# A change to a kernel

A Trainium2 kernel in raw Bass. Each change is traced through the code before it is run; then its result is given, and at the end why.

## The inputs

From the reference program:

~~~python
kernel_name = 'mk_flamingo_gated_d1_seqx_r4_4e5f4d'
~~~

The reference program's inputs, by name, type and shape:

~~~text
x: float32 [8, 256, 512]
ctx_2048: float32 [8, 256, 512]
mask_BxS2_bk0: bool [8, 256]
g_xattn: float32 [1]
g_ffn: float32 [1]
L0_ffn_w_router: float32 [8, 512]
L0_ffn_w_gate: float32 [8, 192, 512]
L0_ffn_w_up: float32 [8, 192, 512]
L0_ffn_w_down: float32 [8, 512, 192]
~~~

## The kernel

This version passes the check below. Parts that the changes do not touch are left out, as marked.

~~~python
import concourse.bass as bass
from concourse import mybir
from concourse.alu_op_type import AluOpType as ALU
from contextlib import ExitStack, nullcontext
B, S, D = 8, 256, 512
T = B * S
E, I = 8, 192
NTK = 16
NT = 39
NTP = 40
NF = 2 * T // 128
KC = 4
DW = 520
NB = 7
ROWS = T + 128 * NB
NU = 5 * E
NST = 8
SPLIT = [0, 1, 2] + [3] * 12 + [1]
EB = 4
NE = 4 * EB - 7
NEP = (NE + 3) // 4 * 4
NL = 32
NXT = 7
EPS = 1e-5
RB = 6
SIDES = [(2, 2, 5), (2, 2, 3), (1, 1, 2), (1, 1, 2), (2, 2, 2), (2, 2, 3), (1, 3, 4), (2, 1, 2)] + [(0, 0, 0)] * 31
AHEAD = 12
SCALE = float(D) ** -0.5
def flamingo(nc, x, ctxn, ctxt, mask, gates, wr, wgu, wd1, wd2, cst, cstb, out):
    fp32 = mybir.dt.float32
    f32r = mybir.dt.float32r
    bf16 = mybir.dt.bfloat16
    i32 = mybir.dt.int32
    u32 = mybir.dt.uint32
    ACT = mybir.ActivationFunctionType
    AX = mybir.AxisListType
    x2s = nc.dram_tensor("x2s", [T, DW], fp32, kind="Internal").ap()
    ctx = ExitStack()
    with ctx:
        def sb(name, shape, dt=fp32, where=None):
            return (where or ctx).enter_context(nc.sbuf_tensor(name, shape, dt))
        def pb(name):
            return ctx.enter_context(nc.psum_tensor(name, [128, 512], fp32))
        def sem(name):
            return ctx.enter_context(nc.semaphore(name))
        WGh = sb("WGh", [128, E, KC, 2 * I], f32r)
        WGl = sb("WGl", [128, E, KC, 2 * I], f32r)
        WD1h = sb("WD1h", [128, E, D], f32r)
        WD1l = sb("WD1l", [128, E, D], f32r)
        WD2 = sb("WD2", [128, E, D], f32r)
        WGhf = WGh[:].rearrange("p e k c -> p (e k c)")
        WGlf = WGl[:].rearrange("p e k c -> p (e k c)")
        CS = sb("CS", [128, 525])
        ident = CS[:, 0:128]
        io128 = CS[:, 128:256]
        tv = CS[:, 256:272]
        io8 = CS[:, 272:304].rearrange("p (i k e) -> p i k e", i=2, k=2)
        lte = CS[:, 320:336].rearrange("p (a e) -> p a e", a=2)
        lq = CS[:, 336:337]
        eq = CS[:, 337:338]
        rcol = CS[:, 338:339]
        eps2 = CS[:, 340:341]
        mhalf = CS[:, 341:342]
        io40 = CS[:, 342:382]
        padr = CS[:, 446:486]
        bit = CS[:, 486:516]
        euler = CS[:, 516:517]
        ones64 = CS[:, 382:446]
        CB = sb("CB", [128, 272], bf16)
        tri = CB[:, 0:128]
        onesb = CB[:, 128:256]
        idb = CB[:, 256:264]
        ebr = CB[:, 264:272]
        WR = sb("WR", [128, KC, E])
        rs1 = sb("rs1", [128, 16])
        rs2 = sb("rs2", [128, 16])
        nb1 = sb("nb1", [128, 16])
        nb2 = sb("nb2", [128, 16])
        mv1 = sb("mv1", [128, 16, 2])
        mv2 = sb("mv2", [128, 16, 2])
        st = sb("st", [128, 2, 6])
        nmx = sb("nmx", [128, 16])
        rsum = sb("rsum", [128, 16])
        rinv = sb("rinv", [128, 16])
        GB = sb("GB", [128, 10])
        comb = sb("comb", [128, 16, E])
        Rn = sb("Rn", [128, 9, E], bf16)
        Rt = sb("Rt", [128, E], bf16)
        MS = sb("MS", [128, 8, 2, E], bf16)
        ERE = sb("ERE", [1, NEP], i32)
        ERL = sb("ERL", [1, NL], i32)
        IXE = sb("IXE", [128, NEP], i32)
        IXI = sb("IXI", [128, NL], i32)
        IXG = sb("IXG", [128, NL], i32)
        TF = sb("TF", [1, 30])
        TW = sb("TW", [1, 30])
        TE = sb("TE", [1, NE - 1])
        TV = sb("TV", [1, NE - 1])
        TNE = sb("TNE", [1, 1], i32)
        TN = sb("TN", [1, 2], i32)
        LN = sb("LN", [1, 1], i32)
        lnf = sb("lnf", [1, 1])
        Y2 = sb("Y2", [128, 2, D])
        Y2T = sb("Y2T", [128, KC, 128])
        WS = sb("WS", [128, 2, 512])
        TA = sb("TA", [128, 4, 128], f32r)
        TB = sb("TB", [128, 4, 128], f32r)
        mrow = sb("mrow", [B, S], mybir.dt.uint8)
        mb = sb("mb", [128, S], bf16)
        gr = sb("gr", [B, 2])
        gt = sb("gt", [B, 2])
        va = sb("va", [B, 1])
        gv = sb("gv", [B, 10])
        mx = sb("mx", [128, 2, 8])
        ix = sb("ix", [128, 2, 8], u32)
        dd = sb("dd", [128, 2, 1])
        e2 = sb("e2", [128, 2, 1])
        den = sb("den", [128, 2, 1])
        cc = sb("cc", [128, 2, 2])
        OH = sb("OH", [128, 2, 2, E])
        pc = sb("pc", [128, 2, 2, E])
        pr = sb("pr", [128, 2, 2, E])
        sl = sb("sl", [128, 2, 2])
        Qi = sb("Qi", [128, 2, 2], i32)
        rr = sb("rr", [128, 2, 2])
        nti = sb("nti", [128, E], i32)
        ntf = sb("ntf", [128, E])
        pn = sb("pn", [128, 2, E])
        sv = sb("sv", [128, 2])
        bad = sb("bad", [128, 1])
        jq = sb("jq", [128, 1])
        lql = sb("lql", [128, 1])
        inc = sb("inc", [128, E])
        sel = sb("sel", [128, NL])
        selE = sb("selE", [128, NL, E], bf16)
        eq8 = lte[:, 1, :]
        Tsb = sb("Tsb", [128, 128])
        zz = Y2T[:, 0, 0:NL]
        EJ = sb("EJ", [128, NTP, E])
        cj8 = sb("cj8", [128, 2, E])
        cj = sb("cj", [128, 4])
        a = ExitStack()
        X = sb("X", [128, NXT, D], where=a)
        CT = sb("CT", [128, 2, KC, S], where=a)
        CX = sb("CX", [128, 2, 2, D], where=a)
        XL = sb("XL", [128, D], where=a)
        XLT = sb("XLT", [128, 2, KC, 128], where=a)
        P = sb("P", [128, 2, S], where=a)
        PT = sb("PT", [128, 2, 2, 128], where=a)
        mbf = P[0:B, 0, :]
        a.close()
        b_ = ExitStack()
        NX = 6
        XG = sb("XG", [128, NX, DW], where=b_)
        sb("past_x", [128, NXT * D - NX * DW], where=b_)
        XTh = sb("XTh", [128, 2, KC, 128], f32r, where=b_)
        XTl = sb("XTl", [128, 2, KC, 128], f32r, where=b_)
        SG = sb("SG", [128, 2, I], where=b_)
        H = sb("H", [128, 2, 256], where=b_)
        HTh = sb("HTh", [128, 2, 2, 128], f32r, where=b_)
        HTl = sb("HTl", [128, 2, 2, 128], f32r, where=b_)
        sb("past_cx", [128, 128], where=b_)
        YT = sb("YT", [128, 5, D], where=b_)
        b_.close()
        A0, A1, S0, S1, PO, PL, PC, PTB = [pb(n) for n in ("A0", "A1", "S0", "S1", "PO", "PL", "PC", "PTB")]
        SC = [S0, S1]
        def yt(j):
            return YT[:, j % NB, :] if j % NB < 5 else WS[:, j % NB - 5, :]
        def xg(j):
            return (j + 2) % NX
        s_c = sem("s_c")
        s_m = sem("s_m")
        s_cb2 = sem("s_cb2")
# ... lines 174 to 222 left out
        s_tsb = sem("s_tsb")
        s_ixpe = sem("s_ixpe")
        s_ixe = sem("s_ixe")
        s_ere = sem("s_ere")
        s_eje = sem("s_eje")
        s_inc = sem("s_inc")
        s_tne = sem("s_tne")
        s_ixp = sem("s_ixp")
        s_ixg = sem("s_ixg")
        s_ixi = sem("s_ixi")
        s_erp = sem("s_erp")
# ... lines 234 to 250 left out
        s_y = sem("s_y")
        s_add = [sem(f"s_add{i}") for i in range(NB)]
        block = ctx.enter_context(nc.Block())
        def part(u):
            return u // 5, (u % 5 if u < NU - 5 else (u - 1) % 5)
        def wunit(u):
            e, n = part(u)
            if n < 3:
                c = slice(1536 * e + 512 * n, 1536 * e + 512 * n + 512)
                return wgu[3 * e + n], WGlf[:, c].bitcast(fp32), WGhf[:, c], WGlf[:, c]
            if n == 4:
                return wd2[e], WS[:, e % 2, :], WD2[:, e, :], WD2[64:128, e, :]
            return wd1[e], WD1l[:, e, :].bitcast(fp32), WD1h[:, e, :], WD1l[:, e, :]
        def units(s):
            return range(*[min(NU, sum(SPLIT[:max(0, n)])) for n in (s, s + 1)])
        def rows(to, k):
            return to[k // 2 * S:(k // 2 + 1) * S, :].rearrange("(p i) d -> p i d", i=2)[:, k % 2, :]
        STEPS = NTK + 9
        def tiles_of(eng):
            eng.wait_ge(s_ln, 1)
            return eng.value_load(LN[0:1, 0:1], min_val=NF, max_val=NT)
        def lives(eng, n, j):
            return eng.If(n > j) if j >= NF else nullcontext()
        @block.sync
        def _(sp):
            def loadx(k):
                if k >= NXT:
                    sp.wait_ge(s_so[k % NXT], 16 * (k // NXT))
                    sp.wait_ge(s_y2, k - NXT + 1)
                sp.dma_start(X[:, k % NXT, :], x[k // 2][:, k % 2, :]).then_inc(s_x[k % NXT], 16)
            def loadct(b):
                if b >= 2:
                    sp.wait_ge(s_sc, 2 * (b - 1))
                sp.dma_start(CT[:, b % 2, :, :], ctxt[b]).then_inc(s_ct[b % 2], 16)
            def loadcx(b):
                if b >= 2:
                    sp.wait_ge(s_pv, 2 * (b - 1))
                sp.dma_start(CX[:, b % 2, :, :], ctxn[b]).then_inc(s_cx[b % 2], 16)
            def loadw(u):
                if u >= NST:
                    sp.wait_ge(s_wh, u - NST + 1)
                if part(u)[1] == 4 and u >= 10:
                    sp.wait_ge(s_wl, 5 * part(u)[0] - 5)
                sp.dma_start(wunit(u)[1], wunit(u)[0]).then_inc(s_ws[u % NST], 16)
# ... lines 295 to 325 left out
            live = tiles_of(sp)
            for i in range(NB):
                sp.wait_ge(s_add[i], 16 * ((NF + NB - 1 - i) // NB))
            for j in range(NF, NT):
                with lives(sp, live, j):
                    sp.wait_ge(s_add[j % NB], 16 * (j // NB + 1))
            for j in range(NT - NX, NT):
                with lives(sp, live, j - NX):
                    sp.wait_ge(s_g[j % NX], 16 * (j // NX + 1))
        @block.gpsimd
        def _(pool):
            pool.wait_ge(s_c, 16)
            last = [None]
            def settle():
                if last[0]:
                    pool.wait_ge(*last[0])
            def rstd(mv, k, rs, s_in, s_out):
                last[0] = (s_out, k + 1)
                pool.wait_ge(s_in, k + 1)
                pool.tensor_tensor(out=rs[:, k:k + 1], in0=mv[:, k, 1:2], in1=mhalf, op=ALU.pow).then_inc(s_out, 1)
            def lo(u):
                pool.wait_ge(s_wh, u + 1)
                _, raw, hi, low = wunit(u)
                half = part(u)[1] == 4
                p = slice(64, 128) if half else slice(0, 128)
                if half:
                    settle()
                pool.tensor_tensor(out=low, in0=raw[p], in1=hi[p].bitcast(fp32), op=ALU.subtract).then_inc(s_wl, 1)
                last[0] = (s_wl, u + 1)
                if half:
                    settle()
            def odds(b):
                pool.wait_ge(s_dd, b + 1)
                pool.wait_ge(s_cb, b)
                pool.tensor_tensor(out=e2[:, :, 0], in0=euler.to_broadcast([128, 2]), in1=dd[:, :, 0], op=ALU.pow)\
                    .then_inc(s_e2, 1)
            def gather(j):
                if j >= NX:
                    pool.wait_ge(s_tx, j - NX + 1)
                    pool.wait_ge(s_cj, j - NX + 1)
                rows, at = (x2s[0:EB * S, :], IXE[:, j:j + 1]) if j < NE else (x2s, IXG[:, j - NE:j - NE + 1])
                pool.indirect_dma_start(out=XG[:, xg(j), :], out_offset=None, in_=rows,
                                        in_offset=bass.IndirectOffsetOnAxis(ap=at, axis=0))\
                    .then_inc(s_g[j % NX], 16)
            def landed(n):
                for i in range(NB):
                    if (n + NB - 1 - i) // NB:
                        pool.wait_ge(s_add[i], 16 * ((n + NB - 1 - i) // NB))
            def stored(*tiles):
                pool.wait_ge(s_y2, max(tiles) + 1)
                for k in tiles:
                    pool.wait_ge(s_so[k % NXT], 16 * (k // NXT + 1))
            def fence(j):
                bits, i = (early, j - 1) if j < NE else (turns[(j - NE - 1) // 15], (j - NE - 1) % 15)
                with pool.If((bits & (1 << i)) != 0):
                    landed(j)
            rstd(mv1, 0, rs1, s_st1, s_rs1)
            rstd(mv1, 1, rs1, s_st1, s_rs1)
            for s in range(NTK + 1):
                for u in units(s - 1)[0:1]:
                    lo(u)
                if s == NTK:
                    pool.wait_ge(s_ixe, 1)
                    pool.wait_ge(s_sy[0], 16 * EB)
                    pool.wait_ge(s_sy[1], 16 * EB)
                    pool.wait_ge(s_scb[0], 16 * EB)
                    stored(9, 10)
                    gather(0)
                if 0 <= s - 3 < NTK:
                    rstd(mv2, s - 3, rs2, s_st2, s_rs2)
                for u in units(s - 1)[1:]:
                    lo(u)
                if s + 2 < NTK:
                    rstd(mv1, s + 2, rs1, s_st1, s_rs1)
            stored(11)
            gather(1)
            rstd(mv2, 14, rs2, s_st2, s_rs2)
            stored(12)
            gather(2)
            rstd(mv2, 15, rs2, s_st2, s_rs2)
            odds(6)
            stored(13)
            gather(3)
            pool.wait_ge(s_tne, 1)
            early = pool.value_load(TNE[0:1, 0:1], min_val=0, max_val=(1 << 13) - 1)
            stored(14, 15)
            for j in range(4, NX):
                gather(j)
            live = None
            for j in range(NT):
                with lives(pool, live, j):
                    if j == 1:
                        odds(7)
                    pool.wait_ge(s_y, j + 1)
                    if j == NE:
                        landed(j)
                    elif j:
                        fence(j)
                    to = IXE[:, j:j + 1] if j < NE else IXI[:, j - NE:j - NE + 1]
                    pool.indirect_dma_start(out=out, out_offset=bass.IndirectOffsetOnAxis(ap=to, axis=0),
                                            in_=yt(j), in_offset=None, compute_op=ALU.add)\
                        .then_inc(s_add[j % NB], 16)
                    if j == 0:
                        gather(NX)
                        gather(NX + 1)
                    if j + NX + 2 == NE:
                        pool.wait_ge(s_ixg, 1)
                        pool.wait_ge(s_sy[0], 16 * 8)
                        pool.wait_ge(s_sy[1], 16 * 8)
                        pool.wait_ge(s_scb[1], 16 * (B - EB))
                    if j + NX + 2 < NT:
                        gather(j + NX + 2)
                    if j == NE - 1:
                        pool.wait_ge(s_tn, 1)
                        pool.wait_ge(s_ixi, 1)
                        turns = [pool.value_load(TN[0:1, g:g + 1], min_val=0, max_val=(1 << 15) - 1)
                                 for g in range(2)]
                        live = tiles_of(pool)
        @block.scalar
        def _(act):
            def store_y2(k):
                act.wait_ge(s_y2, k + 1)
                act.dma_start(rows(x2s, k)[:, 0:D], Y2[:, k % 2, :]).then_inc(s_sy[k % 2], 16)
            def store_x2(k):
                act.wait_ge(s_x2, k + 1)
                act.dma_start(rows(out, k), X[:, k % NXT, :]).then_inc(s_so[k % NXT], 16)
            act.wait_ge(s_m, 32)
            act.activation(gt[:, :], gr[:, :], ACT.Tanh).then_inc(s_gt, 1)
            def ev1(k):
                act.wait_ge(s_t1, k + 1)
                if k >= 2:
                    act.wait_ge(s_sc, k - 1)
                act.activation(XLT[:, k % 2, :, :], A0[:, :].rearrange("p (k c) -> p k c", k=KC), ACT.Copy)\
                    .then_inc(s_xt, 1)
            def exp(k):
                act.wait_ge(s_mx, k + 1)
                if k >= 2:
                    act.wait_ge(s_tp, k - 1)
                act.activation(P[:, k % 2, :], SC[k % 2][:, 0:S], ACT.Exp, bias=nmx[:, k:k + 1], scale=SCALE,
                               accum_out=rsum[:, k:k + 1]).then_inc(s_ex, 1)
            def evp(k):
                act.wait_ge(s_tp, k + 1)
                if k >= 2:
                    act.wait_ge(s_pv, k - 1)
                act.activation(PT[:, k % 2, :, :], SC[k % 2][:, 256:512].rearrange("p (k c) -> p k c", k=2),
                               ACT.Copy).then_inc(s_pt, 1)
            def ev2(k):
                act.wait_ge(s_t2, k + 1)
                if k >= 1:
                    act.wait_ge(s_rt, k)
                act.activation(Y2T[:, :, :], A1[:, :].rearrange("p (k c) -> p k c", k=KC), ACT.Copy)\
                    .then_inc(s_y2t, 1)
            def xln(k):
                act.wait_ge(s_nb1, k + 1)
                if k:
                    act.wait_ge(s_t1, k)
                act.activation(XL[:, :], X[:, k % NXT, :], ACT.Identity, bias=nb1[:, k:k + 1],
                               scale=rs1[:, k:k + 1]).then_inc(s_xl, 1)
            def x2ln(k):
                act.wait_ge(s_nb2, k + 1)
                if k >= 2:
                    act.wait_ge(s_t2, k - 1)
                    act.wait_ge(s_sy[k % 2], 16 * (k // 2))
                act.activation(Y2[:, k % 2, :], X[:, k % NXT, :], ACT.Identity, bias=nb2[:, k:k + 1],
                               scale=rs2[:, k:k + 1]).then_inc(s_y2, 1)
            def hi(u):
                act.wait_ge(s_ws[u % NST], 16 * (u // NST + 1))
                act.activation(wunit(u)[2], wunit(u)[1], ACT.Copy).then_inc(s_wh, 1)
            def weigh(b):
                act.wait_ge(s_dd, b + 1)
                if b:
                    act.wait_ge(s_cb, b)
                act.activation(e2[:, :, :], dd[:, :, :], ACT.Exp).then_inc(s_e2, 1)
            def xhi(j):
                act.wait_ge(s_tx, j + 1)
                if j >= 2:
                    act.wait_ge(s_gu, j - 1)
                act.activation(XTh[:, j % 2, :, :], A0[:, :].rearrange("p (k c) -> p k c", k=KC),
                               ACT.Copy).then_inc(s_xh, 1)
            def silu(j):
                act.wait_ge(s_gu, j + 1)
                if j >= 2:
                    act.wait_ge(s_h, j - 1)
                act.activation(SG[:, j % 2, :], SC[j % 2][:, 0:I], ACT.Silu).then_inc(s_sg, 1)
            def hhi(j):
                act.wait_ge(s_th, j + 1)
                if j >= 2:
                    act.wait_ge(s_dn, j - 1)
                act.activation(HTh[:, j % 2, :, :], SC[j % 2][:, 0:256].rearrange("p (k c) -> p k c", k=2),
                               ACT.Copy).then_inc(s_hh, 1)
            def yev(j):
                act.wait_ge(s_dn, j + 1)
                act.wait_ge(s_cj, j + 1)
                if j >= NB:
                    act.wait_ge(s_add[j % NB], 16 * (j // NB))
                act.activation(yt(j), PO[:, :], ACT.Copy, scale=cj[:, j % 4:j % 4 + 1])\
                    .then_inc(s_y, 1)
# ... lines 523 to 553 left out
            for j in range(NT):
                with lives(act, live, j):
# ... lines 556 to 572 left out
                    if j == 7:
                        act.wait_ge(s_ejp, 1)
                        act.wait_ge(s_er, 1)
                        act.activation(EJ[:, NE:NT, :],
                                       PL[:, 64:64 + (NT - NE) * E].rearrange("p (j e) -> p j e", e=E), ACT.Copy,
                                       scale=GB[:, 8:9]).then_inc(s_ej, 1)
            for j in range(NF, NT + 1):
# ... lines 580 to 582 left out
        def _(dve):
            chain = [0]
            def link(ins):
                chain[0] += 1
                ins.then_inc(s_d, 1)
                dve.wait_ge(s_d, chain[0])
            dve.memset(MS[:, :, :, :], 0.0).then_inc(s_ms0, 1)
            dve.memset(Rn[:, 0, :], 0.0).then_inc(s_rn, 1)
            dve.memset(mb[:, :], 0.0)
            dve.memset(sel[:, :], 0.0)
            link(dve.memset(gv[:, :], 0.0))
            def mark(ins):
                chain[0] += 1
                ins.then_inc(s_d, 1)
                return chain[0]
            def need(n):
                dve.wait_ge(s_d, n)
            def stats(src, mv, k, s_out):
                n = mark(dve.bn_stats(st[:, k % 2, :], src))
                yield
                need(n)
                n = mark(dve.bn_aggr(mv[:, k, :], st[:, k % 2, :]))
                yield
                need(n)
                dve.tensor_scalar(mv[:, k, 1:2], mv[:, k, 1:2], EPS, None, ALU.add).then_inc(s_out, 1)
                yield
            def st1(k):
                dve.wait_ge(s_x[k % NXT], 16 * (k // NXT + 1))
                yield from stats(X[:, k % NXT, :], mv1, k, s_st1)
            def nbias(mv, rs, nb, k, s_in, s_out):
                dve.wait_ge(s_in, k + 1)
                dve.tensor_scalar(nb[:, k:k + 1], mv[:, k, 0:1], rs[:, k:k + 1], -1.0, ALU.mult, ALU.mult)\
                    .then_inc(s_out, 1)
                yield
            def rowmax(k):
                dve.wait_ge(s_sc, k + 1)
                n = mark(dve.reduce_max(nmx[:, k:k + 1], SC[k % 2][:, 0:S], AX.X))
                yield
                need(n)
                dve.tensor_scalar(nmx[:, k:k + 1], nmx[:, k:k + 1], -SCALE, None, ALU.mult).then_inc(s_mx, 1)
                yield
            done = {}
            def norm(k):
                if k == 0:
                    dve.wait_ge(s_gb, 1)
                    dve.tensor_copy(GB[:, :], PC[:, 0:10]).then_inc(s_gbc, 1)
                    dve.wait_ge(s_gbc, 1)
                dve.wait_ge(s_ex, k + 1)
                n = mark(dve.reciprocal(rinv[:, k:k + 1], rsum[:, k:k + 1]))
                yield
                need(n)
                n = mark(dve.tensor_tensor(rinv[:, k:k + 1], rinv[:, k:k + 1], GB[:, k // 2:k // 2 + 1], ALU.mult))
                done[k] = n
                yield
            def x2(k):
                need(done[k])
                dve.wait_ge(s_pv, k + 1)
                xt = X[:, k % NXT, :]
                dve.scalar_tensor_tensor(out=xt, in0=PO[:, :], scalar=rinv[:, k:k + 1], in1=xt,
                                         op0=ALU.mult, op1=ALU.add).then_inc(s_x2, 1)
                yield
                dve.wait_ge(s_x2, k + 1)
                yield from stats(xt, mv2, k, s_st2)
# ... lines 646 to 661 left out
            def ranks(b):
# ... lines 663 to 666 left out
                need(n)
                dve.tensor_tensor(MS[:, b, :, :], OH[:, :, 0, :], OH[:, :, 1, :], ALU.add).then_inc(s_ms, 1)
                yield
                if b >= RB:
                    return
                dve.wait_ge(s_ms, b + 1)
                dve.wait_ge(s_rn, b + 1)
                n = mark(dve.tensor_tensor(Rt[:, :], Rn[:, b, :], MS[:, b, 0, :], ALU.add))
                yield
                need(n)
                dve.tensor_tensor(Rn[:, b + 1, :], Rt[:, :], MS[:, b, 1, :], ALU.add).then_inc(s_rn, 1)
                yield
            def slots(b):
                dve.wait_ge(s_cum, b + 1)
                dve.tensor_tensor(pr[:, :, :, :], OH[:, :, :, :],
                                  PC[:, 0:16].rearrange("p (i e) -> p i e", i=2).unsqueeze(2)
                                  .to_broadcast([128, 2, 2, E]), ALU.mult).then_inc(s_cr, 1)
                yield
                dve.wait_ge(s_cr, b + 1)
                n = mark(dve.reduce_sum(sl[:, :, :], pr[:, :, :, :], AX.X))
                yield
                need(n)
                n = mark(dve.tensor_scalar(Qi[:, :, :], sl[:, :, :], 1.0 / 128, -0.49609375, ALU.mult, ALU.add))
                yield
                need(n)
                n = mark(dve.scalar_tensor_tensor(out=rr[:, :, :], in0=Qi[:, :, :], scalar=-128.0, in1=sl[:, :, :],
                                                  op0=ALU.mult, op1=ALU.add))
                yield
                if b:
# ... lines 696 to 701 left out
                for i in range(2):
                    for k in range(2):
                        dve.tensor_scalar(TB[:, 2 * i + k, :], io128, rr[:, i, k:k + 1],
                                          tv[:, 2 * b + i:2 * b + i + 1], ALU.is_equal, ALU.mult).then_inc(s_oh, 1)
                        yield
            def coefs(b):
                dve.wait_ge(s_e2, b + 1)
                n = mark(dve.tensor_scalar(den[:, :, :], e2[:, :, :], 1.0, None, ALU.add))
                yield
                need(n)
                n = mark(dve.reciprocal(cc[:, :, 0:1], den[:, :, :]))
                yield
                need(n)
                n = mark(dve.tensor_tensor(cc[:, :, 1:2], cc[:, :, 0:1], e2[:, :, :], ALU.mult))
                yield
                need(n)
                n = mark(dve.tensor_tensor(pc[:, :, :, :], OH[:, :, :, :],
                                           cc[:, :, :].unsqueeze(3).to_broadcast([128, 2, 2, E]), ALU.mult))
                yield
                need(n)
                dve.tensor_tensor(comb[:, 2 * b:2 * b + 2, :], pc[:, :, 0, :], pc[:, :, 1, :], ALU.add)\
                    .then_inc(s_cb, 1)
                yield
            def chosen(turn, counts, half, lqx, n):
                dve.tensor_scalar(nti[:, :], counts, 1.0 / 128, half, ALU.mult, ALU.add).then_inc(s_nti, 1)
                yield
                dve.wait_ge(s_nti, turn)
# ... lines 729 to 731 left out
                n0 = mark(dve.tensor_tensor(pn[:, :, :], lte, ntf[:, :].unsqueeze(1).to_broadcast([128, 2, E]),
                                            ALU.mult))
                yield
                need(n0)
                n0 = mark(dve.reduce_sum(sv[:, :], pn[:, :, :], AX.X))
                yield
                need(n0)
                n0 = mark(dve.tensor_scalar(bad[:, :], sv[:, 1:2], lq, 1000.0, ALU.is_le, ALU.mult))
                yield
                need(n0)
                n0 = mark(dve.scalar_tensor_tensor(out=jq[:, :], in0=sv[:, 0:1], scalar=lqx, in1=bad[:, :],
                                                   op0=ALU.add, op1=ALU.add))
                yield
                need(n0)
                n0 = mark(dve.tensor_scalar(sel[:, 0:n], io40[:, 0:n], jq[:, 0:1], None, ALU.is_equal))
                yield
                need(n0)
                dve.tensor_tensor(selE[:, 0:n, :], sel[:, 0:n].unsqueeze(2).to_broadcast([128, n, E]),
                                  eq8.unsqueeze(1).to_broadcast([128, n, E]), ALU.mult).then_inc(s_sel, 1)
                yield
            def braid(p, q):
                for _ in p:
                    next(q, None)
                    yield
                yield from q
            def queue(*parts):
                for p in parts:
                    yield from p
            side = []
            def weave(main, every):
                def step():
                    while side:
                        if next(side[0], side) is not side:
                            return
                        side.pop(0)
# ... lines 767 to 769 left out
                        step()
                    wait = 2 if every else 1
                while every > 1 and side:
                    step()
            for _ in st1(0):
                pass
            dve.wait_ge(s_c, 16)
            dve.wait_ge(s_m, 32)
            link(dve.tensor_scalar(mbf, mrow[:, :], 1e30, -1e30, ALU.mult, ALU.add))
            for _ in nbias(mv1, rs1, nb1, 0, s_rs1, s_nb1):
                pass
            link(dve.tensor_reduce(va[:, :], mrow[:, :], AX.X, ALU.max))
            dve.tensor_scalar(mb[0:B, :], mbf, va[:, 0:1], None, ALU.mult).then_inc(s_mb, 1)
            dve.wait_ge(s_gt, 1)
            link(dve.tensor_scalar(gv[:, 0:8], ident[0:B, 0:B], va[:, 0:1], gt[:, 0:1], ALU.mult, ALU.mult))
            dve.tensor_scalar(gv[:, 8:9], ident[0:B, 0:1], gt[:, 1:2], None, ALU.mult).then_inc(s_gv, 1)
            for _ in queue(st1(1), nbias(mv1, rs1, nb1, 1, s_rs1, s_nb1)):
                pass
            def table():
                dve.wait_ge(s_tab, EB)
                dve.tensor_copy(Tsb[:, :], PTB[:, 0:128]).then_inc(s_tsb, 1)
                yield
            def first_rows():
                dve.wait_ge(s_ixpe, 1)
                dve.tensor_scalar(IXE[:, :], A0[:, 0:NEP], float(T), float(T - 1), ALU.add, ALU.min)\
                    .then_inc(s_ixe, 1)
                yield
            def first_experts():
                dve.tensor_copy(ERE[:, :], A0[0:1, 16:16 + NEP]).then_inc(s_ere, 1)
                yield
                ej = A0[:, 32:32 + NE * E]
                dve.tensor_scalar(EJ[:, 0:NE, :], ej.rearrange("p (j e) -> p j e", e=E), GB[:, 8:9], None, ALU.mult)\
                    .then_inc(s_eje, 1)
                yield
                dve.reduce_sum(inc[:, :], ej.rearrange("p (j e) -> p e j", e=E), AX.X).then_inc(s_inc, 1)
                yield
            def taken():
                dve.wait_ge(s_ere, 1)
                n = mark(dve.tensor_tensor(TE[:, :], ERE[:, 1:NE], ERE[:, 0:NE - 1], ALU.not_equal))
                yield
                need(n)
                n = mark(dve.tensor_tensor(TV[:, :], TE[:, :], bit[0:1, 0:NE - 1], ALU.mult))
                yield
                need(n)
                n = mark(dve.reduce_sum(TE[:, 0:1], TV[:, :], AX.X))
                yield
                need(n)
                dve.tensor_copy(TNE[:, :], TE[:, 0:1]).then_inc(s_tne, 1)
                yield
                dve.wait_ge(s_inc, 1)
                n = mark(dve.tensor_tensor(pn[:, :, :], lte, inc[:, :].unsqueeze(1).to_broadcast([128, 2, E]),
                                           ALU.mult))
                yield
                need(n)
                n = mark(dve.reduce_sum(sv[:, :], pn[:, :, :], AX.X))
                yield
                need(n)
                n = mark(dve.tensor_scalar(bad[:, :], sv[:, 1:2], lq, 1000.0, ALU.is_gt, ALU.mult))
                yield
                need(n)
                n = mark(dve.scalar_tensor_tensor(out=jq[:, :], in0=sv[:, 0:1], scalar=-1.0, in1=bad[:, :],
                                                  op0=ALU.mult, op1=ALU.add))
                yield
                need(n)
                lql_at.append(mark(dve.scalar_tensor_tensor(out=lql[:, :], in0=lq, scalar=sv[:, 1:2], in1=jq[:, :],
                                                            op0=ALU.subtract, op1=ALU.add)))
                yield
            def last_tiles():
                dve.wait_ge(s_tab, B)
                dve.tensor_tensor(Tsb[:, :], PTB[:, 0:128], Tsb[:, :], ALU.add).then_inc(s_tsb, 1)
                yield
                dve.wait_ge(s_ixp, 1)
                dve.tensor_scalar(IXG[:, :], PC[:, 0:NL], float(T), float(T - 1), ALU.add, ALU.min).then_inc(s_ixg, 1)
                yield
                n = mark(dve.scalar_tensor_tensor(out=zz, in0=PC[:, 0:NL], scalar=0.0, in1=padr[:, 0:NL],
                                                  op0=ALU.is_equal, op1=ALU.mult))
                yield
                need(n)
                dve.scalar_tensor_tensor(out=IXI[:, :], in0=PC[:, 0:NL], scalar=float(T), in1=zz,
                                         op0=ALU.add, op1=ALU.add).then_inc(s_ixi, 1)
                yield
                dve.wait_ge(s_ejp, 1)
                dve.tensor_copy(ERL[:, :], PL[0:1, 16:16 + NL]).then_inc(s_er, 1)
                yield
                n = mark(dve.reduce_sum(lnf[:, :], ntf[0:1, :], AX.X))
                yield
                need(n)
                dve.tensor_copy(LN[:, :], lnf[:, :]).then_inc(s_ln, 1)
                yield
                dve.wait_ge(s_er, 1)
                n = mark(dve.tensor_tensor(TF[:, :], ERL[:, 1:31], ERL[:, 0:30], ALU.not_equal))
                yield
                need(n)
                n = mark(dve.tensor_tensor(TW[:, :], TF[:, :], bit[0:1, :], ALU.mult))
                yield
                need(n)
                n = mark(dve.reduce_sum(TF[:, 0:2], TW[:, :].rearrange("p (g b) -> p g b", g=2), AX.X))
                yield
                need(n)
                dve.tensor_copy(TN[:, :], TF[:, 0:2]).then_inc(s_tn, 1)
                yield
            lql_at = []
            def whole():
                dve.wait_ge(s_cum, EB)
                yield from chosen(1, PC[:, 16:24], -0.49609375, lq, NE)
            def left():
                need(lql_at[0])
                dve.wait_ge(s_cnt, 1)
                yield from chosen(2, PL[:, 0:8], 0.49609375, lql[:, 0:1], NL)
            def xlo(j):
                dve.wait_ge(s_xh, j + 1)
                dve.tensor_tensor(XTl[:, j % 2, :, :], A0[:, :].rearrange("p (k c) -> p k c", k=KC),
                                  XTh[:, j % 2, :, :].bitcast(fp32), ALU.subtract).then_inc(s_xlo, 1)
            def mul(j):
                dve.wait_ge(s_sg, j + 1)
                if j >= 2:
                    dve.wait_ge(s_th, j - 1)
                dve.tensor_tensor(H[:, j % 2, 0:I], SG[:, j % 2, :], SC[j % 2][:, I:2 * I], ALU.mult)
                dve.tensor_tensor(H[:, j % 2, I:256], SG[:, j % 2, 128:I], SC[j % 2][:, I + 128:2 * I], ALU.mult)\
                    .then_inc(s_h, 1)
            def hlo(j):
                dve.wait_ge(s_hh, j + 1)
                dve.tensor_tensor(HTl[:, j % 2, :, :],
                                  SC[j % 2][:, 0:256].rearrange("p (k c) -> p k c", k=2),
                                  HTh[:, j % 2, :, :].bitcast(fp32), ALU.subtract).then_inc(s_hl, 1)
            def coef(j):
                if j >= 4:
                    dve.wait_ge(s_y, j - 3)
                link(dve.tensor_tensor(cj8[:, j % 2, :], XG[:, xg(j), D:DW], EJ[:, j, :], ALU.mult))
                dve.reduce_sum(cj[:, j % 4:j % 4 + 1], cj8[:, j % 2, :], AX.X).then_inc(s_cj, 1)
            for s in range(NTK + 1):
# ... lines 901 to 932 left out
            def steps(n):
                for _ in range(n):
                    while side and next(side[0], side) is side:
                        side.pop(0)
            def first_xlo():
                xlo(0)
                yield
# ... lines 940 to 945 left out
            for j in range(NT):
                with lives(dve, live, j):
# ... lines 948 to 951 left out
                    if j == AHEAD:
                        live = tiles_of(dve)
                    steps(SIDES[j][0])
                    if j + 1 < NT:
                        xlo(j + 1)
                    dve.wait_ge(s_g[j % NX], 16 * (j // NX + 1))
                    if j == NE:
                        dve.wait_ge(s_ej, 1)
                    coef(j)
                    steps(SIDES[j][1])
                    hlo(j)
                    steps(SIDES[j][2])
        @block.tensor
        def _(pe):
            def warm(n, m=CB[:, 0:128]):
                for _ in range(n):
                    pe.matmul(S0[:, 0:128], m, m, start=True, stop=True)
            def t1(k):
                pe.wait_ge(s_xl, k + 1)
                if k:
                    pe.wait_ge(s_xt, k)
                for c in range(KC):
                    m = pe.transpose(A0[:, 128 * c:128 * c + 128], XL[:, 128 * c:128 * c + 128], ident)
                m.then_inc(s_t1, 1)
            def tp(k):
                pe.wait_ge(s_ex, k + 1)
                for c in range(2):
                    m = pe.transpose(SC[k % 2][:, 256 + 128 * c:384 + 128 * c],
                                     P[:, k % 2, 128 * c:128 * c + 128], ident)
                m.then_inc(s_tp, 1)
            def score(k):
                b = k // 2
                pe.wait_ge(s_xt, k + 1)
                pe.wait_ge(s_ct[b % 2], 16 * (b // 2 + 1))
                if k >= 2:
                    pe.wait_ge(s_pt, k - 1)
                pe.matmul(SC[k % 2][:, 0:S], idb[:, b:b + 1].to_broadcast([128, 128]), mb[:, :], start=True, stop=False)
                for c in range(KC):
                    m = pe.matmul(SC[k % 2][:, 0:S], XLT[:, k % 2, c, :], CT[:, b % 2, c, :],
                                  start=False, stop=(c == KC - 1))
                m.then_inc(s_sc, 1)
            def pv(k):
                b = k // 2
                pe.wait_ge(s_pt, k + 1)
                pe.wait_ge(s_cx[b % 2], 16 * (b // 2 + 1))
                if k:
                    pe.wait_ge(s_x2, k)
                for c in range(2):
                    m = pe.matmul(PO[:, :], PT[:, k % 2, c, :], CX[:, b % 2, c, :], start=(c == 0), stop=(c == 1))
                m.then_inc(s_pv, 1)
            def t2(k):
                pe.wait_ge(s_y2, k + 1)
                if k:
                    pe.wait_ge(s_y2t, k)
                for c in range(KC):
                    m = pe.transpose(A1[:, 128 * c:128 * c + 128], Y2[:, k % 2, 128 * c:128 * c + 128], ident)
                m.then_inc(s_t2, 1)
            def rt(k):
                pe.wait_ge(s_y2t, k + 1)
                b, i = k // 2, k % 2
                if i == 0 and b:
                    pe.wait_ge(s_lc, b)
                for c in range(KC):
                    m = pe.matmul(PL[:, 8 * i:8 * i + 8], Y2T[:, c, :], WR[:, c, :], start=(c == 0), stop=(c == KC - 1))
                m.then_inc(s_rt, 1)
            def cum(b):
# ... lines 1018 to 1022 left out
                if b == EB - 1:
                    pe.wait_ge(s_rn, EB + 1)
                    pe.matmul(PC[:, 16:24], onesb, Rn[:, EB, :], start=True, stop=True)
                if b == EB:
                    pe.wait_ge(s_nti, 1)
                pe.wait_ge(s_rn, min(b, RB) + 1)
                for i in range(2):
                    o = PC[:, 8 * i:8 * i + 8]
                    pe.matmul(o, tri, MS[:, b, i, :], start=True, stop=False)
                    pe.matmul(o, onesb, ebr, start=False, stop=False)
                    for t in range(2 * RB, 2 * b) if b > RB else ():
                        pe.matmul(o, onesb, MS[:, t // 2, t % 2, :], start=False, stop=False)
                    if i:
                        pe.matmul(o, onesb, MS[:, b, 0, :], start=False, stop=False)
                    m = pe.matmul(o, onesb, Rn[:, min(b, RB), :], start=False, stop=True)
                m.then_inc(s_cum, 1)
            def tab(b):
                for n in range(4):
                    pe.wait_ge(s_oh, 4 * b + n + 1)
                    if b == EB and n == 0:
                        pe.wait_ge(s_tsb, 1)
                    m = pe.matmul(PTB[:, 0:128], TA[:, n, :], TB[:, n, :], start=(b in (0, EB) and n == 0),
                                  stop=(b in (EB - 1, B - 1) and n == 3))
                m.then_inc(s_tab, 1)
            zeros = MS[:, :, :, :].rearrange("p b i e -> p (b i e)")
            pe.wait_ge(s_ms0, 1)
            pe.wait_ge(s_c, 16)
            def first_list():
                pe.wait_ge(s_xt, NTK)
                pe.wait_ge(s_sel, 1)
                pe.wait_ge(s_tsb, 1)
                pe.matmul(A0[:, 0:NEP], Tsb[:, :], sel[:, 0:NEP], start=True, stop=True)
                pe.matmul(A0[0:1, 16:16 + NEP], eq, sel[:, 0:NEP], start=True, stop=True)
                pe.matmul(A0[:, 32:32 + NE * E], onesb, selE[:, 0:NE, :].rearrange("p j e -> p (j e)"),
                          start=True, stop=True).then_inc(s_ixpe, 1)
            def count():
                pe.wait_ge(s_ms, B)
                pe.wait_ge(s_lc, B)
                for t in range(2 * RB, 2 * B):
                    pe.matmul(PL[:, 0:8], onesb, MS[:, t // 2, t % 2, :], start=(t == 2 * RB), stop=False)
                pe.matmul(PL[:, 0:8], onesb, Rn[:, RB, :], start=False, stop=True).then_inc(s_cnt, 1)
            def last_list():
                pe.wait_ge(s_sel, 2)
                pe.matmul(PL[0:1, 16:16 + NL], eq, sel[:, :], start=True, stop=True)
                pe.matmul(PL[:, 64:64 + (NT - NE) * E], onesb,
                          selE[:, 0:NT - NE, :].rearrange("p j e -> p (j e)"), start=True, stop=True)\
                    .then_inc(s_ejp, 1)
            def last_rows():
                pe.wait_ge(s_cr, B)
                pe.wait_ge(s_tsb, 2)
                pe.matmul(PC[:, 0:NL], Tsb[:, :], sel[:, :], start=True, stop=True).then_inc(s_ixp, 1)
            for s in range(NTK):
                t1(s)
                if s == 0:
                    warm(20, zeros)
                if s >= 2:
                    tp(s - 2)
                if s == 1:
                    pe.wait_ge(s_cb2, 32)
                    pe.wait_ge(s_mb, 1)
                if s >= 1:
                    score(s - 1)
                if s == 2 * EB + 5:
                    tab(EB - 2)
                    cum(EB - 1)
                if s == 1:
                    pe.wait_ge(s_gv, 1)
                    for h in range(2):
                        m = pe.matmul(PC[64 * h:64 * h + 64, 0:10], ones64[0:B, :], gv[:, :], start=True, stop=True)
                    m.then_inc(s_gb, 1)
                if s >= 4:
                    rt(s - 4)
                if s >= 2:
                    pv(s - 2)
                if s >= 3:
                    t2(s - 3)
                if s >= 7 and s % 2 == 1 and s != 2 * EB + 5:
                    cum((s - 7) // 2)
                if s >= 9 and s % 2 == 1 and s < 2 * EB + 5:
                    tab((s - 9) // 2)
                if s == 2 * EB + 6:
                    tab(EB - 1)
            tp(14)
            first_list()
            score(15)
# ... lines 1108 to 1111 left out
            def experts(j, numbers, i):
                found = nc.values_load_multi_w_load_instructions(
                    numbers[0:1, i:i + 4], engines=[mybir.EngineType.PE], min_val=0, max_val=E - 1,
                    skip_runtime_bounds_check_because="each is a column number below E, picked by a one-hot product")[1]
                return {j + i: found[i] for i in range(4)}
            def tx(j):
                pe.wait_ge(s_g[j % NX], 16 * (j // NX + 1))
                if j:
                    pe.wait_ge(s_xlo, j)
                for c in range(KC):
                    m = pe.transpose(A0[:, 128 * c:128 * c + 128],
                                     XG[:, xg(j), 128 * c:128 * c + 128], ident)
                m.then_inc(s_tx, 1)
            def gu(j, e):
                if j >= 2:
                    pe.wait_ge(s_hl, j - 1)
                o = SC[j % 2][:, 0:2 * I]
                pe.wait_ge(s_xh, j + 1)
                for c in range(KC):
                    pe.matmul(o, XTh[:, j % 2, c, :], WGh[:, bass.ds(e, 1), c, :], start=(c == 0), stop=False)
                    pe.matmul(o, XTh[:, j % 2, c, :], WGl[:, bass.ds(e, 1), c, :], start=False, stop=False)
                pe.wait_ge(s_xlo, j + 1)
                for c in range(KC):
                    m = pe.matmul(o, XTl[:, j % 2, c, :], WGh[:, bass.ds(e, 1), c, :], start=False, stop=(c == KC - 1))
                m.then_inc(s_gu, 1)
            def th(j):
                pe.wait_ge(s_h, j + 1)
                o = SC[j % 2]
                for c in range(2):
                    m = pe.transpose(o[:, 128 * c:128 * c + 128], H[:, j % 2, 128 * c:128 * c + 128], ident)
                m.then_inc(s_th, 1)
            def down(j, e):
# ... lines 1144 to 1148 left out
                pe.wait_ge(s_hh, j + 1)
                pe.matmul(o, HTh[:, j % 2, 0, :], WD1h[:, bass.ds(e, 1), :], start=True, stop=False)
                pe.matmul(o, HTh[:, j % 2, 0, :], WD1l[:, bass.ds(e, 1), :], start=False, stop=False)
                pe.matmul(o, HTh[:, j % 2, 1, :], WD2[:, bass.ds(e, 1), :], start=False, stop=False)
                pe.wait_ge(s_hl, j + 1)
                pe.matmul(o, HTl[:, j % 2, 0, :], WD1h[:, bass.ds(e, 1), :], start=False, stop=False)
                pe.matmul(o, HTl[:, j % 2, 1, :], WD2[:, bass.ds(e, 1), :], start=False, stop=True)\
                    .then_inc(s_dn, 1)
            pe.wait_ge(s_ixe, 1)
            pe.wait_ge(s_eje, 1)
            pe.wait_ge(s_inc, 1)
            pe.wait_ge(s_ere, 1)
            tx(0)
# ... lines 1162 to 1165 left out
            for j in range(NT):
                with lives(pe, live, j):
# ... lines 1168 to 1185 left out
                    if j == 6:
                        last_list()
                        tab(7)
                    if j % 2 == 1 and 2 * j + 2 < NEP:
                        own.update(experts(2 * j + 2, ERE, 2 * j + 2))
                    if j == NE - 1:
                        pe.wait_ge(s_er, 1)
                    if j >= NE - 1 and (j - NE) % 2 == 1 and 2 * (j - NE) + 2 < NT - NE:
                        i = 2 * (j - NE) + 2
                        own.update(experts(NE + i, ERL, i))
                    if j == AHEAD + NT - NF:
                        live = tiles_of(pe)
# ... lines 1198 to 1209 left out
def _consts():
# ... lines 1211 to 1217 left out
    c[:, 272:304] = np.tile(np.arange(8), 4)[None, :]
# ... lines 1219 to 1225 left out
    c[:, 382:446] = 1.0
    c[:, 446:486] = p[:, None] + 128 * (np.arange(40) % NB)[None, :]
    c[:, 486:516] = 2.0 ** (np.arange(30) % 15)[None, :]
    c[:, 516] = np.e
    return c
def kernel(**inputs):
# ... lines 1232 to 1261 left out
    for name, v in arrays.items():
        feed[f"in_{name}"] = v
        args.append(nc.dram_tensor(f"in_{name}", v.shape, mybir.dt.from_np(v.dtype), kind="ExternalInput").ap())
    args.append(nc.dram_tensor("out_0", (ROWS, D), mybir.dt.float32, kind="ExternalOutput").ap())
# ... lines 1266 to 1269 left out
~~~

## The check

Each version is built for the chip and then run in the instruction-level simulator with its race detector on. The run must end, and the outputs must be finite and agree with the reference within bounds. A version can fail by a data race, a semaphore race, a deadlock, NaN or inf, wrong values, a read of memory that it has not written, or a refusal by the build. The simulator fills memory that was never written with NaN and refuses most reads of bytes that still belong to an earlier tile.

## Change 1, to the kernel above

~~~diff
--- before.py
+++ after.py
@@ -23,7 +23,7 @@
 NXT = 7
 EPS = 1e-5
 RB = 6
-SIDES = [(2, 2, 5), (2, 2, 3), (1, 1, 2), (1, 1, 2), (2, 2, 2), (2, 2, 3), (1, 3, 4), (2, 1, 2)] + [(0, 0, 0)] * 31
+SIDES = [(2, 2, 5), (2, 2, 3), (1, 1, 2), (1, 1, 2), (2, 2, 2), (2, 2, 3), (1, 3, 4), (2, 1, 4)] + [(0, 0, 0)] * 31
 AHEAD = 12
 SCALE = float(D) ** -0.5
 def flamingo(nc, x, ctxn, ctxt, mask, gates, wr, wgu, wd1, wd2, cst, cstb, out):
@@ -95,6 +95,8 @@
         TF = sb("TF", [1, 30])
         TW = sb("TW", [1, 30])
         TE = sb("TE", [1, NE - 1])
+        ME = sb("ME", [1, NE - 1])
+        ML = sb("ML", [1, 30])
         TV = sb("TV", [1, NE - 1])
         TNE = sb("TNE", [1, 1], i32)
         TN = sb("TN", [1, 2], i32)
@@ -367,10 +369,8 @@
                 pool.indirect_dma_start(out=XG[:, xg(j), :], out_offset=None, in_=rows,
                                         in_offset=bass.IndirectOffsetOnAxis(ap=at, axis=0))\
                     .then_inc(s_g[j % NX], 16)
-            def landed(n):
-                for i in range(NB):
-                    if (n + NB - 1 - i) // NB:
-                        pool.wait_ge(s_add[i], 16 * ((n + NB - 1 - i) // NB))
+            def landed(j):
+                pool.wait_ge(s_add[j % NB], 16 * (j // NB + 1))
             def stored(*tiles):
                 pool.wait_ge(s_y2, max(tiles) + 1)
                 for k in tiles:
@@ -378,7 +378,7 @@
             def fence(j):
                 bits, i = (early, j - 1) if j < NE else (turns[(j - NE - 1) // 15], (j - NE - 1) % 15)
                 with pool.If((bits & (1 << i)) != 0):
-                    landed(j)
+                    landed(j - 1)
             rstd(mv1, 0, rs1, s_st1, s_rs1)
             rstd(mv1, 1, rs1, s_st1, s_rs1)
             for s in range(NTK + 1):
@@ -417,8 +417,10 @@
                     if j == 1:
                         odds(7)
                     pool.wait_ge(s_y, j + 1)
+                    if j >= 2:
+                        landed(j - 2)
                     if j == NE:
-                        landed(j)
+                        landed(j - 1)
                     elif j:
                         fence(j)
                     to = IXE[:, j:j + 1] if j < NE else IXI[:, j - NE:j - NE + 1]
@@ -801,6 +803,8 @@
                 dve.tensor_scalar(EJ[:, 0:NE, :], ej.rearrange("p (j e) -> p j e", e=E), GB[:, 8:9], None, ALU.mult)\
                     .then_inc(s_eje, 1)
                 yield
+                dve.tensor_tensor(ME[:, :], A0[0:1, 161:160 + NE], A0[0:1, 128:127 + NE], ALU.is_ge)
+                yield
                 dve.reduce_sum(inc[:, :], ej.rearrange("p (j e) -> p e j", e=E), AX.X).then_inc(s_inc, 1)
                 yield
             def taken():
@@ -808,7 +812,11 @@
                 n = mark(dve.tensor_tensor(TE[:, :], ERE[:, 1:NE], ERE[:, 0:NE - 1], ALU.not_equal))
                 yield
                 need(n)
-                n = mark(dve.tensor_tensor(TV[:, :], TE[:, :], bit[0:1, 0:NE - 1], ALU.mult))
+                dve.wait_ge(s_inc, 1)
+                n = mark(dve.tensor_tensor(TV[:, :], TE[:, :], ME[:, :], ALU.mult))
+                yield
+                need(n)
+                n = mark(dve.tensor_tensor(TV[:, :], TV[:, :], bit[0:1, 0:NE - 1], ALU.mult))
                 yield
                 need(n)
                 n = mark(dve.reduce_sum(TE[:, 0:1], TV[:, :], AX.X))
@@ -848,6 +856,9 @@
                 dve.scalar_tensor_tensor(out=IXI[:, :], in0=PC[:, 0:NL], scalar=float(T), in1=zz,
                                          op0=ALU.add, op1=ALU.add).then_inc(s_ixi, 1)
                 yield
+                n = mark(dve.tensor_tensor(ML[:, :], PC[0:1, 129:159], PC[0:1, 64:94], ALU.is_ge))
+                yield
+                need(n)
                 dve.wait_ge(s_ejp, 1)
                 dve.tensor_copy(ERL[:, :], PL[0:1, 16:16 + NL]).then_inc(s_er, 1)
                 yield
@@ -860,7 +871,10 @@
                 n = mark(dve.tensor_tensor(TF[:, :], ERL[:, 1:31], ERL[:, 0:30], ALU.not_equal))
                 yield
                 need(n)
-                n = mark(dve.tensor_tensor(TW[:, :], TF[:, :], bit[0:1, :], ALU.mult))
+                n = mark(dve.tensor_tensor(TW[:, :], TF[:, :], ML[:, :], ALU.mult))
+                yield
+                need(n)
+                n = mark(dve.tensor_tensor(TW[:, :], TW[:, :], bit[0:1, :], ALU.mult))
                 yield
                 need(n)
                 n = mark(dve.reduce_sum(TF[:, 0:2], TW[:, :].rearrange("p (g b) -> p g b", g=2), AX.X))
@@ -1054,7 +1068,10 @@
                 pe.matmul(A0[:, 0:NEP], Tsb[:, :], sel[:, 0:NEP], start=True, stop=True)
                 pe.matmul(A0[0:1, 16:16 + NEP], eq, sel[:, 0:NEP], start=True, stop=True)
                 pe.matmul(A0[:, 32:32 + NE * E], onesb, selE[:, 0:NE, :].rearrange("p j e -> p (j e)"),
-                          start=True, stop=True).then_inc(s_ixpe, 1)
+                          start=True, stop=True)
+                pe.matmul(A0[0:1, 128:128 + NEP], Tsb[:, 0:1], sel[:, 0:NEP], start=True, stop=True)
+                pe.matmul(A0[0:1, 160:160 + NEP], Tsb[:, 127:128], sel[:, 0:NEP], start=True, stop=True)\
+                    .then_inc(s_ixpe, 1)
             def count():
                 pe.wait_ge(s_ms, B)
                 pe.wait_ge(s_lc, B)
@@ -1070,7 +1087,10 @@
             def last_rows():
                 pe.wait_ge(s_cr, B)
                 pe.wait_ge(s_tsb, 2)
-                pe.matmul(PC[:, 0:NL], Tsb[:, :], sel[:, :], start=True, stop=True).then_inc(s_ixp, 1)
+                pe.matmul(PC[:, 0:NL], Tsb[:, :], sel[:, :], start=True, stop=True)
+                pe.matmul(PC[0:1, 64:64 + NL], Tsb[:, 0:1], sel[:, :], start=True, stop=True)
+                pe.matmul(PC[0:1, 128:128 + NL], Tsb[:, 127:128], sel[:, :], start=True, stop=True)\
+                    .then_inc(s_ixp, 1)
             for s in range(NTK):
                 t1(s)
                 if s == 0:
~~~

### Trace

1. The diff in order.
- `SIDES[7]` goes from `(2, 1, 2)` to `(2, 1, 4)`, so its total goes from 50 to 52.
- New SBUF tiles are `ME` [1, 8] and `ML` [1, 30].
- `landed(n)` waited for all of the first n scatters. `landed(j)` now waits for scatter j only, on `s_add[j % NB]`.
- `fence(j)` calls `landed(j - 1)`. The loop adds `landed(j - 2)` for j >= 2, and at `j == NE` calls `landed(j - 1)`.
- `first_experts` gains a `tensor_tensor` from A0 into `ME`.
- `taken` gains `wait_ge(s_inc, 1)` and a multiply by `ME`.
- `last_tiles` gains a `tensor_tensor` from PC into `ML` and a multiply by it.
- `first_list` gains matmuls into A0 columns 128:140 and 160:172, and `s_ixpe` moves to the last one.
- `last_rows` gains matmuls into PC columns 64:96 and 128:160, and `s_ixp` moves to the last one.

2. `landed` by hand, with NB=7 and NE=9. Does any older scatter escape?
- At j=2 the pool waits for scatter 0, `s_add[0]` >= 16.
- At j=8 it waits for scatter 6, `s_add[6]` >= 16.
- At j=9 it waits for 7, `s_add[0]` >= 32, and for 8, `s_add[1]` >= 32.
- At j=38 it waits for 36, `s_add[1]` >= 96.

Each turn retires one more scatter, so at turn j everything through j-2 has landed and only j-1 can be in flight. Scatter j+7 shares a semaphore with j but is issued after `landed(j + 5)`, so no two increments of one semaphore overlap. The counts close.

3. Pair indices. `fence(j)` uses bit j-1 early, and `TE[i]` compares `ERE[i+1]` with `ERE[i]`, which is the pair (j-1, j). `ME[i]` compares column 161+i, slot 127 of tile i+1, with column 128+i, slot 0 of tile i. `A0[0:1, 161:160 + NE]` is 161:169 and `128:127 + NE` is 128:136, eight each. PC 129:159 and 64:94 are thirty each, matching `ERL[:, 1:31]` and `ERL[:, 0:30]`. Shapes and pairing agree.

4. Is "last slot of j+1 >= first slot of j" a sufficient overlap test? `IXE` is `A0 + T` clipped to T-1, so table values are row - T. An empty slot is 0, which makes a partial next tile compare true, the safe side. Slots run by batch, then i, then p: in `cum`, i=1 adds `MS[:, b, 0, :]` on top of `tri`. Rows are 256b+2p+i by `rows`, so slots are even rows first and then odd rows within a batch, not monotone in row. If tile j-1 starts among a batch's even rows at offset 200 and tile j ends among its odd rows at offset 51, the test says 51 < 200, yet both may hold an odd row up to 51. The filter therefore has a hole. Reaching it needs adjacent experts whose counts straddle half a batch, so it depends on the data.

5. New PE writes. `Tsb[:, 0:1]` is a [128,1] fp32 stationary operand, the same form as `eq`; `sel[:, 0:NEP]` has 12 columns and the outputs are one partition. Columns up to 172 of A0 and 160 of PC fit one 512-column bank. Every matmul here is a single-shot group with `start=True`; the Trainium skill's PSUM page says this clears bits, not data, so earlier results in the bank survive. `last_rows` waits for `s_cr` >= 8, and each cum's groups are complete by then. The semaphores sit on the last matmul, and the TensorE page has matmuls completing in program order. This closes.

6. Who protects A0 after the read into `ME`? `tx(0)` overwrites A0[:, 0:512]. PE first waits `s_inc`, posted by the `reduce_sum` behind the `ME` instruction on the FIFO DVE. `taken` also waits `s_inc` before reading `ME`. `ML` is read after `need(n)`. Both tiles are written before their first read.

7. Operand legality of the two compares. The `ME` line is `dve.tensor_tensor(ME[:, :], A0[0:1, 161:160 + NE], A0[0:1, 128:127 + NE], ALU.is_ge)`. A0 comes from `pb`, which calls `nc.psum_tensor`, so both tensor inputs lie in PSUM. `ML` takes two slices of PC, also from `pb`. The Trainium skill's PSUM page says a VectorE instruction may take at most one tensor input from PSUM, and that given two, trn2 reads the second as zeros. Do the neighbours do likewise? `x2` pairs PO with X, `mul` pairs SG with SC, `xlo` pairs A0 with XTh, `last_tiles` pairs PTB with Tsb, and `zz` pairs PC with padr. Each has one PSUM input. The new lines are the only printed ones with two.

8. Effect if the instruction is not refused. With the second input as zeros, `ME` becomes "last slot >= 0". A full tile has values row - T < 0, so the bit drops; the early tiles' fences would vanish. Two accumulating scatters with common rows could then be in flight together, and the DMA page says such additions are lost. If both inputs are instead read truly, only step 4's hole remains. The rule is broken either way; the same page reports no error from the chip, so detection falls to the builder or the simulator.

9. Side budget. `last_tiles` gains two yields, for `ML` and the extra `TW` multiply, and `SIDES` grows by two. `taken` and `first_experts` gain one each. `s_tn` is needed by the pool at j=8, and `SIDES` is zero from j=8 on. Where `taken` is queued is left out, so a shortfall of one step cannot be shown or excluded.

10. Weighing. The double PSUM operand is certain: it is there on every schedule and is met when the instruction is built, before any semaphore or scatter runs. The row-order hole depends on the data, and the side budget rests on unseen lines. The forecast is a refusal of the `ME`/`ML` compares as operands the hardware rules do not allow. Uncertainty remains because the skill records silent zeros on silicon rather than a build message.

Verdict before the run: the build refuses it (chance of passing: 30 in 100).

### Result

The version was refused by the build.

~~~text
AssertionError: ran out of SBUF while allocating tensor PT (dt.float32[128, 2, 2, 128]); need 2048B, have 1952B (base=227392, top=229344)
  line 1286, in kernel: flamingo(nc, *args)
  line 151, in flamingo: PT = sb("PT", [128, 2, 2, 128], where=a)
  line 41, in sb: return (where or ctx).enter_context(nc.sbuf_tensor(name, shape, dt))
~~~

## Trying a fix

The message says `PT` needs 2048 bytes per partition and 1952 remain between base 227392 and top 229344, a shortage of 96. The change's `ME` takes 8 fp32, 32 bytes, and `ML` takes 30, 120 bytes, likely padded to 128; without them the earlier slack would be 64. A repair must give back at least 96 bytes. `TV` and `TW` are idle until the products that consume the two masks, so each can hold its mask and both new tiles go, without shrinking any buffer. The same two compares carry step 7's double PSUM input, so one side is first copied to SBUF. Step 4's hole lies inside one batch, so a margin of 255 rows closes it.

~~~diff
--- before.py
+++ after.py
@@ -96,6 +96,4 @@
         TW = sb("TW", [1, 30])
         TE = sb("TE", [1, NE - 1])
-        ME = sb("ME", [1, NE - 1])
-        ML = sb("ML", [1, 30])
         TV = sb("TV", [1, NE - 1])
         TNE = sb("TNE", [1, 1], i32)
@@ -804,6 +802,7 @@
                     .then_inc(s_eje, 1)
                 yield
-                dve.tensor_tensor(ME[:, :], A0[0:1, 161:160 + NE], A0[0:1, 128:127 + NE], ALU.is_ge)
-                yield
+                link(dve.tensor_copy(TV[:, :], A0[0:1, 128:127 + NE]))
+                link(dve.scalar_tensor_tensor(out=TV[:, :], in0=A0[0:1, 161:160 + NE], scalar=255.0, in1=TV[:, :],
+                                              op0=ALU.add, op1=ALU.is_ge))
                 dve.reduce_sum(inc[:, :], ej.rearrange("p (j e) -> p e j", e=E), AX.X).then_inc(s_inc, 1)
                 yield
@@ -814,7 +813,5 @@
                 need(n)
                 dve.wait_ge(s_inc, 1)
-                n = mark(dve.tensor_tensor(TV[:, :], TE[:, :], ME[:, :], ALU.mult))
-                yield
-                need(n)
+                link(dve.tensor_tensor(TV[:, :], TE[:, :], TV[:, :], ALU.mult))
                 n = mark(dve.tensor_tensor(TV[:, :], TV[:, :], bit[0:1, 0:NE - 1], ALU.mult))
                 yield
@@ -857,7 +854,7 @@
                                          op0=ALU.add, op1=ALU.add).then_inc(s_ixi, 1)
                 yield
-                n = mark(dve.tensor_tensor(ML[:, :], PC[0:1, 129:159], PC[0:1, 64:94], ALU.is_ge))
-                yield
-                need(n)
+                link(dve.tensor_copy(TW[:, :], PC[0:1, 64:94]))
+                link(dve.scalar_tensor_tensor(out=TW[:, :], in0=PC[0:1, 129:159], scalar=255.0, in1=TW[:, :],
+                                              op0=ALU.add, op1=ALU.is_ge))
                 dve.wait_ge(s_ejp, 1)
                 dve.tensor_copy(ERL[:, :], PL[0:1, 16:16 + NL]).then_inc(s_er, 1)
@@ -872,5 +869,5 @@
                 yield
                 need(n)
-                n = mark(dve.tensor_tensor(TW[:, :], TF[:, :], ML[:, :], ALU.mult))
+                n = mark(dve.tensor_tensor(TW[:, :], TF[:, :], TW[:, :], ALU.mult))
                 yield
                 need(n)
~~~

With `ME` and `ML` gone the SBUF total equals the kernel's before the change, so `PT` fits. Each compare reads one PSUM tensor, and `link` orders every copy, compare and product. Three added yields go, so the larger `SIDES[7]` covers the one left in `last_tiles`. Risks are the early `s_inc` wait in `taken`, should left-out lines interleave it with `first_experts`, and a race from the thinner scatter waits. Both seem smaller than the certain shortage that is cured. Chance of passing: 77 in 100.

The patched version passed the check.

The run confirms that the allocations fit once `ME` and `ML` are gone; the patched version was not run on a chip. It cures the fault. The margin of 255 was not tested alone, and with the margin more pairs of tiles can fence than with the change's own compare. `link` does not order "every copy, compare and product": both products into `TW`, and the one with `bit` into `TV`, use `mark` and `need`.

## Why change 1 failed

Every SBUF tile open at once must fit in the bytes of one partition, and a one-partition tile takes its bytes on every partition; the limit met here comes from the build's own message. Before the change only some 56 bytes were spare at `PT`, counted without padding, and that slack was all that protected it. `ME` alone would fit; `ML` does not. Allocation stopped the build before it reached either compare.

On a chip. The build refuses this version, so no program exists and nothing reaches a chip.

The trace in hindsight. The trace expected a refusal, but for a wrong cause: step 7 decided it on two PSUM inputs, while the build stopped on SBUF space. Step 10's "it is there on every schedule and is met when the instruction is built, before any semaphore or scatter runs" is false as the first event, since the allocation of `PT` failed earlier. Step 1 listed `ME` and `ML` as new tiles, but no step added up their 152 bytes. The two-PSUM-input fault is real by the skill's PSUM page; the patched version no longer has it, and whether the builder would have refused it was not run. Step 4's row-order hole was not exercised by change 1, which the build refused. Step 9 rested on left-out lines; the patched version passed with three of the added yields removed, so the run does not show whether the change's own side budget would have sufficed.

To carry over. When a change adds even one-partition SBUF tiles to a kernel whose allocations are nearly full, add up the bytes per partition at the largest allocation point before examining instructions, because here 152 bytes exceeded the remaining room.
